# A change to a kernel

A Trainium2 kernel in raw Bass. Each change is traced through the code before it is run; then its result is given, and at the end why.

## The inputs

From the reference program:

~~~python
kernel_name = 'mk_gnn_resnorm_d1_gnn_r16_466f2a'
~~~

The reference program's inputs, by name, type and shape:

~~~text
x: float32 [3125, 128]
src: int32 [100000]
dst: int32 [100000]
edge_type_5: int32 [100000]
L0_gnn_W_Q: float32 [5, 8, 128, 16]
L0_gnn_W_K: float32 [5, 8, 128, 16]
L0_gnn_W_V: float32 [5, 8, 128, 16]
L0_gnn_attn_bias: float32 [5, 8]
L0_gnn_out_proj_w: float32 [128, 128]
L0_gnn_out_proj_b: float32 [128]
L0_gnn_ln_gamma: float32 [128]
L0_gnn_ln_beta: float32 [128]
~~~

## The kernel

This version passes the check below. Parts that the changes do not touch are left out, as marked.

~~~python
import concourse.bass as bass
from concourse import mybir
from contextlib import ExitStack
from dataclasses import dataclass, field
N = 3125
E = 100000
R = 5
H = 8
D = 16
C = 128
NB = 25
NQ = 196
HQ = 100
NQP = 2 * HQ
NT = 4 * NQ
KEYS = N * R
DUP_ROW = KEYS + 128
ROWS = 16128
QW = C + H
AW = C + H
NEG = -1.0e9
FAR = -1.0e30
LOW = -1.0e38
TINY = 2.0 ** -100
EPS = 1e-5
SPAN = 24
SLOTS = 64
KR = 15
OR = 4
AR = 4
MR = 3
PUT_M = range(1, 64)
PF = 3
POOL = 12000
COUNT = 21
STG = 4
G = 3
STREAM = 66
NW = STREAM
LASTW = NW - 1
QW512 = 512
GH = G * R * H
MROW = 641
# ... lines 44 to 47 left out
ALU = mybir.AluOpType
ACT = mybir.ActivationFunctionType
AX = mybir.AxisListType
def low_block(q):
    return max(16 * q - 30, 0) // 128
def last_block(q):
    return min((16 * q + 58) // 128, NB - 1)
def turn_of(m):
    if m < 192:
        return m // G, m % G
    if m < NQ:
        return 64 + (m - 192) // 2, (m - 192) % 2
    return STREAM, m - NQ
def quad_of(m):
    i, g = turn_of(m)
    return STREAM * g + i
def home(m):
    if m in (1, 2):
        return KR + m - 1
    if m >= NQ:
        return KR + m - NQ
    return m % KR
FIRST_Q = (0, 8, 16, 17)
def need(b):
    return min(m for m in range(NQ) if low_block(quad_of(m)) <= b <= last_block(quad_of(m)))
LATER_Q = sorted((b for b in range(NB) if b not in FIRST_Q), key=need)
QSTEPS = 7
# ... lines 75 to 77 left out
    def __init__(self, ap):
        self.ap = ap
        self.off = 0
    def take(self, shape, dt=F32, parts=128):
        n = 1
        for k in shape:
            n *= k
        words = n if dt not in (BF16,) else (n + 1) // 2
        a = self.ap[0:parts, self.off:self.off + words]
        self.off += words
        if dt != F32:
            a = a.bitcast(dt)
        names = "abcde"[:len(shape)]
        if len(shape) > 1:
            a = a.rearrange(f"p ({' '.join(names)}) -> p {' '.join(names)}",
                            **{m: k for m, k in zip(names, shape)})
        return a
def counts(steps):
    n, at = 0, {}
    for name, times in steps:
        n += times
        at[name] = n
    return at
END = 193
FRONT = [*range(192), 192, 194, 196, 193, 195, 197]
IN_RING, EARLY_HOT = 183, 192
LATE = 19
LATE_ROOTS = [(4, 1), (4, 2), (5, 1), (6, 1), (5, 2), (6, 2), (7, 1), (8, 1), (7, 2), (9, 1), (8, 2), (9, 2)]
def root_count(g, k):
    return 2 * g + k if g < 4 else 9 + LATE_ROOTS.index((g, k))
VSET = counts([
    ("fd", 1), ("same", 1), ("differ", 1), ("reset", 1), ("reld", 1), ("relm", 1), ("pad", 1), ("relk", 1),
    ("n0f", 1), ("n0m", 3), ("kbm", 1), ("v1", 1), ("v2", 1), ("v3", 1), ("v3r", 1), ("wqs", 1), ("negb", 1),
    ("kvi", 1), ("keyf", 1), ("reln", 1), ("ohl", NQ + 2 - EARLY_HOT), ("pen0", 1), ("pen1", 1), ("pen2", 1), ("sel", 1), ("pen", 1),
    ("v6", 1), ("v7", 1), ("v67", 1), ("tot", 1), ("tot1", 1), ("totr", 1), ("flag", 1),
    ("npid", 1), ("one", 1), ("eps", 1), ("tiny", 1), ("LW", 1), ("LX", 1), ("clamp", 1), ("aggT", 1), ("beb2", 1),
    ("eq0 0", 1), ("eb 0", 1), ("eh 0", 1), ("er 0", 1), ("em 0", 1), ("el 0", 1),
    ("eq0 1", 1), ("eb 1", 1), ("eh 1", 1), ("er 1", 1), ("em 1", 1), ("el 1", 1),
    ("eq0 2", 1), ("eb 2", 1), ("eh 2", 1), ("er 2", 1), ("em 2", 1), ("el 2", 1),
    ("eq0 3", 1), ("eb 3", 1), ("eh 3", 1), ("er 3", 1), ("em 3", 1), ("el 3", 1)])
def steps_of(bound):
    runs, q = [], 0
    while q < NQ:
        end = q
        while end < NQ and bound(end) == bound(q):
            end += 1
        runs.append((q, end, bound(q)))
        q = end
    return runs
LIMITS = [steps_of(lambda q: 128 * (last_block(q) + 1) - 26), steps_of(lambda q: 128 * low_block(q))]
PSET = counts([("id0", 1), ("id", 1), ("pid", 1), ("io32", 1), ("io5", 1), ("ones", 1),
               ("lims", len(LIMITS[0]) + len(LIMITS[1]))])
PIECES = ((0, 2), (2, 6), (6, 13), (13, NB))
X_IN = {4: 0, 8: 1, 12: 2, 16: 3, 20: 4}
X_ADD = {s + 6: k for s, k in X_IN.items()}
def runs(i, lo, hi, shift, size, *more):
    at = [t for t in range(lo + 1, hi) if (512 * i + t + shift) % size == 0 or t in more]
    ends = [lo, *at, hi]
    return list(zip(ends, ends[1:]))
def reach(i, kind):
    lo, hi = {"forward": (0, 512), "backward": (-64, 512), "shift": (-64, 448),
              "total": (-128, 448), "weigh": (-128, 384)}[kind]
    if i == 0:
        lo = 0
    if i == LASTW:
        hi = 576
    return lo, hi
RING = 2048
def forward_runs(i):
    return runs(i, *reach(i, "forward"), 0, 1024, 512)
def backward_runs(i):
    return runs(i, *reach(i, "backward"), 0, RING, 512)[::-1]
def shift_runs(i):
    return runs(i, *reach(i, "shift"), 0, 512)
def sum_runs(i):
    return runs(i, *reach(i, "shift"), 64, RING, 512)
def total_runs(i):
    return runs(i, *reach(i, "total"), 64, RING, 512)[::-1]
def norm_runs(i):
    return runs(i, *reach(i, "weigh"), 64, RING)
def weigh_runs(i):
    return runs(i, *reach(i, "weigh"), 0, RING)
FORWARD = counts([(i, len(forward_runs(i))) for i in range(NW)])
BACKWARD = counts([(i, len(backward_runs(i))) for i in range(NW)])
SHIFT = counts([(i, len(shift_runs(i))) for i in range(NW)])
SUM = counts([(i, len(sum_runs(i))) for i in range(NW)])
TOTAL = counts([(i, len(total_runs(i))) for i in range(NW)])
NORM = counts([(i, len(norm_runs(i))) for i in range(NW)])
WEIGH = counts([(i, len(weigh_runs(i))) for i in range(NW)])
# ... lines 167 to 180 left out
SIZES = (5, 5, 5, 4, 1, 1, 1, 1, 1, 1)
LAST_FRONTS = {186: 195, 187: 196, 188: 196, 189: 197, 190: 197, 191: 197,
               192: 199, 193: 199, 194: 200, 195: 200, 196: 201, 197: 201}
def collected_in(t):
    return t + 2 if t % 3 == 2 else t + 1
def added_in(t):
    return (collected_in(t) + 2) // 3 * 3
# ... lines 188 to 223 left out
def build(nc, x_t, x_b, w_kv, w_q, w_o, params, edges, natural, firsts, out):
    ctx = ExitStack()
    with ctx:
        def sb(name, shape, dt=F32):
            return ctx.enter_context(nc.sbuf_tensor(name, shape, dt))
        def ps(name, shape, dt=F32):
            return ctx.enter_context(nc.psum_tensor(name, shape, dt))
        def sem(name):
            return ctx.enter_context(nc.semaphore(name))
        def sems(name, n):
            return [sem(f"{name}{k}") for k in range(n)]
        KV = nc.dram_tensor("KVtab", [NB * 640, 2 * C], F32).ap()
        QT = nc.dram_tensor("Qtab", [NB * 640, QW], F32).ap()
        QF = nc.dram_tensor("Qfast", [NB * 640, 3 * C], BF16).ap()
        MX = nc.dram_tensor("MXtab", [ROWS, H], F32).ap()
        ACC = nc.dram_tensor("ACCtab", [ROWS, AW], F32).ap()
        RK = nc.dram_tensor("Ktab", [NQP, 512], BF16).ap()
        MT = nc.dram_tensor("Mtab", [NQP, 2 * MROW], BF16).ap()
# ... lines 242 to 246 left out
        aggT = sb("aggT", [128, NB * 128 + 32])
# ... lines 248 to 252 left out
        beb2 = sb("beb2", [128, C])
# ... lines 254 to 260 left out
        clamp = sb("clamp", [GH, 1])
        pid = sb("pid", [128, 1])
        io32 = sb("io32", [128, 32], BF16)
        n0m = sb("n0m", [1, NQ + 2], I32)
        kbm = sb("kbm", [1, NQ + 2], I32)
        flag = sb("flag", [1, 1], I32)
        pp = [ps(f"pp{i}", [128, 512]) for i in range(4)]
        LT = ps("LT", [128, 1536])
        pp += [LT[:, 0:512], LT[:, 512:1024], ps("pp6", [128, 512]), LT[:, 1024:1536]]
        put = LT[0:GH, 512:1536].bitcast(BF16).rearrange("p (e k) -> p e k", k=2)
        early = Region(pool[:, :])
        xT = early.take([NB * 128])
        W = early.take([2, R, C])
        stg = early.take([STG, R, 2 * C])
        relk = early.take([2, 512], BF16, HQ)
        mask = early.take([2, MROW, 2], BF16, HQ)
        assert early.off <= POOL
# ... lines 278 to 313 left out
        L = room.take([NT * H])
# ... lines 315 to 322 left out
        GX = room.take([H, 128])
        gmx = room.take([H])
        ex = room.take([H])
        EV = room.take([AW])
# ... lines 327 to 348 left out
        Xb = room.take([RING], parts=GH)
# ... lines 350 to 354 left out
        Tt = sb("Tt", [GH, 704])
        Yt = sb("Yt", [GH, 704])
        mk = sb("mk", [GH, MR, MROW, 2], BF16)
        carry = sb("carry", [GH, 64])
        av = sb("av", [128, AR, 4 * C])
        rkb = sb("rkb", [128, 3, 512], BF16)
        qwin = sb("qwin", [128, 2, 3 * C], BF16)
        xqT = sb("xqT", [128, 2, C])
        ohn = sb("ohn", [128, AR, 4, 32])
        ohl = sb("ohl", [128, NQ + 2 - EARLY_HOT, 4, 32])
        LW = sb("LW", [128, 3, 4, G, H])
        LX = sb("LX", [128, 4, G, H])
        LM = sb("LM", [128, 2, 4 * G, R, H])
        npid = sb("npid", [128, 1])
        one = sb("one", [128, 1])
        epst = sb("epst", [128, 1])
        tiny = sb("tiny", [128, 1])
# ... lines 372 to 374 left out
        vset, counted, pset = sem("vset"), sem("counted"), sem("pset")
# ... lines 376 to 392 left out
        kv_in = sems("kv_in", 6)
        rk_in, keys_dist, onehot = sems("rk_in", 3), sem("keys_dist"), sem("onehot")
        qwin_in, tq_stored, xq_in = sems("qwin_in", 3), sems("tq_stored", 2), sems("xq_in", 2)
        qsum, qcut = sem("qsum"), sem("qcut")
        q_expanded, q_times_k, logit = sem("q_expanded"), sem("q_times_k"), sem("logit")
        mask_in, spread_out, kept, turned = sems("mask_in", MR), sem("spread_out"), sem("kept"), sem("turned")
        masks_put, carried = sem("masks_put"), sem("carried")
        run_max, full_max, below, exped = sem("run_max"), sem("full_max"), sem("below"), sem("exped")
        run_sum, full_sum, logged, normed, weight = (
            sem("run_sum"), sem("full_sum"), sem("logged"), sem("normed"), sem("weight"))
        attn, nodes, weighed, collected, added = (
            sem("attn"), sem("nodes"), sem("weighed"), sem("collected"), sem("added"))
        late_x = sem("late_x")
# ... lines 406 to 410 left out
        plan = schedule()
        step_of = {o: k for k, v in plan.done.items() for o in v}
        def group(o):
            return [g for g, members in enumerate(plan.groups) if o in members][0]
        def quads_until(i):
            return len([m for m in range(NQ) if turn_of(m)[0] <= i])
        def collected_until(s):
            return sum(len(v) for k, v in plan.fronts.items() if collected_in(k) <= s)
        def added_until(s):
            return sum(len(v) for k, v in plan.fronts.items() if added_in(k) <= s)
        def parts(ap):
            return ap.rearrange("p (r c) -> p r c", c=C)
        def lift(e, b, to, w, r0, r1):
            return e.matmul(to, xT[:, b * 128:(b + 1) * 128],
                            w[:, r0:r1, :].rearrange("p r c -> p (r c)"), start=True, stop=True)
        def way(e):
            e.wait_ge(vset, VSET["flag"])
            reg = e.alloc_register("way")
            e.reg_load(reg, flag[0:1, 0:1])
            return e.snap(reg, min_val=0, max_val=1)
        def window(e, regs, table, k, scale, last):
            base = k - k % 8
            n = min(8, last - base)
            if k % 8 == 0:
                e.load(regs[:n], table[0:1, base:base + n])
            return e.snap(regs[k % 8], min_val=0, max_val=(N - 1) * scale)
        def at_ring(buf, i, lo, hi, shift):
            p = (512 * i + lo + shift) % RING
            return buf[:, p:p + hi - lo]
        def turned_at(i, lo, hi):
            return LT[0:GH, lo:hi] if lo >= 0 else carry[:, 64 + lo:64 + hi]
        def mask_at(i, kind, lo, hi, shift):
            if lo >= 512:
                i, lo, hi = i + 1, lo - 512, hi - 512
            return mk[:, i % MR, 128 + shift + lo:128 + shift + hi, 1 - kind]
        def bank_of(n):
            if n == 66:
                return pp[3][:, 96:192]
            return pp[{64: 2, 65: 3}.get(n, 6)][:, 0:96]
        def backward_mask(i, lo, hi):
            if i in PUT_M:
                return put[:, 128 + lo:128 + hi, 1]
            return mask_at(i, 0, lo, hi, 1)
        def sum_mask(i, lo, hi):
            if i in PUT_M:
                return put[:, 127 + lo:127 + hi, 0]
            return mask_at(i, 1, lo, hi, 0)
        def total_mask(i, lo, hi):
            if i in PUT_M:
                return put[:, 128 + lo:128 + hi, 0]
            return mask_at(i, 1, lo, hi, 1)
        def sums_at(f):
            if f < END - 12:
                k, bank = (f + 2) % 3, pp[0]
            elif f < END - 10:
                k, bank = f - END + 12, pp[1]
            else:
                k, bank = (f - END + 10) % 3, pp[(f - END + 10) // 3 % 2]
            return bank[:, 32 * k:32 * (k + 1)]
        def project_at(o):
            if o < LATE:
                k = plan.done[step_of[o]].index(o)
                return pp[0][:, 128 * (k + 1):128 * (k + 2)]
            return {19: pp[7][:, 0:128], 20: pp[5][:, 0:128], 21: pp[5][:, 128:256],
                    22: pp[7][:, 128:256], 23: pp[7][:, 256:384], 24: pp[5][:, 256:384]}[o]
        def hot_at(f):
            return ohn[:, f % AR, :, :] if f < EARLY_HOT else ohl[:, f - EARLY_HOT, :, :]
        def mark_nodes(e, f):
            q = quad_of(FRONT[f])
            return e.tensor_tensor(hot_at(f), reln[:, 4 * q:4 * q + 4, None].broadcast_to([128, 4, 32]),
                                   io32[:, None, :].broadcast_to([128, 4, 32]), ALU.is_equal)
        def weighed_at(f):
            if f >= IN_RING:
                return kv[:, home(FRONT[f]), :, 0:C]
            return av[:, f % AR, :].rearrange("p (j c) -> p j c", j=4)
        def sync_setup(e):
            for k in range(2):
# ... lines 488 to 513 left out
        def table_stored(e):
            for k in range(STG):
                e.wait_ge(kv_stored[k], 16 * len(range(k, NB, STG)))
        def early_made(e):
            e.wait_ge(vset, VSET["el 3"])
        def queries_stored(e):
            for n in range(len(FIRST_Q)):
                e.wait_ge(qf_stored[n], 16)
# ... lines 522 to 549 left out
            def load_keys(m):
                if m == 0:
                    e.wait_ge(rk_stored, 2 * 16)
                if m >= 3:
                    e.wait_ge(keys_dist, m - 2)
                q = quad_of(m)
                e.dma_start(rkb[:, m % 3, :], RK[q:q + 1, :].partition_broadcast(128)).then_inc(rk_in[m % 3], 16)
            def load_q(m):
                q = quad_of(m)
                for b in range(low_block(q), last_block(q) + 1):
                    if b in FIRST_Q:
                        e.wait_ge(qf_stored[FIRST_Q.index(b)], 16)
                    else:
                        n = LATER_Q.index(b)
                        e.wait_ge(tq_stored[n % 2], 16 * (n // 2 + 1))
                if m >= 2:
                    e.wait_ge(q_expanded, m - 1)
                e.dma_start(qwin[:, m % 2, :],
                            QF[bass.ds(window(e, kq, kbm, m, R, NQ), 128), :]).then_inc(qwin_in[m % 3], 16)
            def load_x(n):
                if n >= 2:
                    e.wait_ge(qsum, 6 * (n - 2) + 4)
                b = LATER_Q[n]
                e.dma_start(xqT[:, n % 2, :], x_t[:, b * 128:(b + 1) * 128]).then_inc(xq_in[n % 2], 16)
            def load_masks(i):
                if i == 0:
                    e.wait_ge(mt_stored, 2 * 16)
                if i >= MR:
                    e.wait_ge(full_sum, TOTAL[i - MR])
                for g in range(G):
                    q = STREAM * g + i
                    e.dma_start(mk[g * R * H:(g + 1) * R * H, i % MR, :, :].rearrange("p e k -> p (e k)"),
                                MT[q:q + 1, :].partition_broadcast(R * H)).then_inc(mask_in[i % MR], 16)
            def put_early(n):
                e.wait_ge(vset, VSET[f"el {n}"])
                q = FIRST_Q[n]
                e.dma_start(QF[q * 640:(q + 1) * 640, :].rearrange("(p r) c -> p (r c)", r=R),
                            eqb[:, n, :, :, :].rearrange("p r m c -> p (r m c)")).then_inc(qf_stored[n], 16)
# ... lines 588 to 629 left out
        def sync(e):
            sync_setup(e)
            with e.If(way(e)):
                sync_general(e)
            with e.Else():
                sync_fast(e)
                queries_stored(e)
            table_stored(e)
            e.wait_ge(rk_stored, 2 * 16)
            e.wait_ge(mt_stored, 2 * 16)
            e.wait_ge(clamp_in, G * 16)
# ... lines 641 to 655 left out
        def scalar_general(e):
# ... lines 657 to 665 left out
            for b in range(NB):
                for k in range(2):
                    e.wait_ge(gf_vec, 1 + 13 * b + (4 if k == 0 else 11))
                    e.activation(fsd[:, b % 2:b % 2 + 1], fmv[:, b % 2, 1:2], ACT.Sqrt,
                                 bias=feps[:, 0:1]).then_inc(gf_root, 1)
        def scalar_fast(e):
            def keys(m):
                e.wait_ge(rk_in[m % 3], 16 * (m // 3 + 1))
                if m >= 1:
                    e.wait_ge(onehot, m)
                else:
                    e.wait_ge(q_lift, len(FIRST_Q))
                    e.wait_ge(q4_lift, len(FIRST_Q))
                    table_stored(e)
                e.activation(ab[:, :], rkb[:, m % 3, :], ACT.Abs, bias=npid[:, 0:1]).then_inc(keys_dist, 1)
                e.wait_ge(keys_dist, m + 1)
                if m >= OR:
                    e.wait_ge(q_expanded, m - OR + 1)
                e.activation(ohr[:, m % OR, :], ab[:, :], ACT.Relu, bias=one[:, 0:1], scale=-1.0).then_inc(onehot, 1)
            def take_q(s):
                n, turn = divmod(s, QSTEPS)
                if turn < 6 and n < len(LATER_Q):
                    half, part = divmod(turn, 3)
                    r0, r1 = (0, 4) if half == 0 else (4, R)
                    e.wait_ge(qsum, 6 * n + turn + 1)
                    if n >= 1:
                        e.wait_ge(tq_stored[(n - 1) % 2], 16 * ((n - 1) // 2 + 1))
                    e.activation(stc[:, r0:r1, part, :], parts(pp[1][:, 0:(r1 - r0) * C]), ACT.Copy).then_inc(qcut, 1)
            def exp_shift(i):
                lo, hi = reach(i, "shift")
                e.wait_ge(below, SHIFT[i])
                if i >= 1:
                    e.wait_ge(run_sum, SUM[i - 1])
                e.activation(Et[:, 0:hi - lo], at_ring(Xb, i, lo, hi, 64), ACT.Exp, scale=-1.0).then_inc(exped, 1)
            def keep_turned(i):
                e.wait_ge(below, SHIFT[i])
                e.activation(carry[:, :], LT[0:GH, 448:512], ACT.Copy).then_inc(carried, 1)
            def put_masks(i):
                e.wait_ge(mask_in[i % MR], 48 * (i // MR + 1))
                e.wait_ge(full_sum, TOTAL[i - 1])
                e.activation(LT[0:GH, 512:1152], mk[:, i % MR, 1:641, :].rearrange("p e k -> p (e k)").bitcast(F32),
                             ACT.Copy).then_inc(masks_put, 1)
            def log_total(i):
                lo, hi = reach(i, "weigh")
                e.wait_ge(full_sum, TOTAL[i])
                e.activation(Tt[:, 0:hi - lo], Tt[:, 0:hi - lo], ACT.Ln, bias=tiny[0:GH, 0:1]).then_inc(logged, 1)
            def exp_weigh(i):
                lo, hi = reach(i, "weigh")
                e.wait_ge(normed, NORM[i])
                for a, b in weigh_runs(i):
                    if i >= 4:
                        e.wait_ge(attn, i - 3)
                    e.activation(at_ring(Wb, i, a, b, 0), Yt[:, a - lo:b - lo], ACT.Exp, scale=-1.0).then_inc(weight, 1)
            def root(g, k):
                lo, hi = plan.groups[g][0], plan.groups[g][-1] + 1
                y = sd[:, k - 1, lo % 10:(hi - 1) % 10 + 1]
                if k == 1:
                    e.wait_ge(mean1, 2 * hi)
                else:
                    e.wait_ge(mean2, hi)
                e.activation(y, mv[:, k - 1, lo % 10:(hi - 1) % 10 + 1, 1], ACT.Ln, bias=epst[:, 0:1]).then_inc(root_log, 1)
                e.wait_ge(root_log, root_count(g, k))
                e.activation(y, y, ACT.Exp, scale=-0.5).then_inc(root_done, 1)
            e.preload_act_table_set("natural_log_exp_and_others")
            keys(0)
            keys(1)
            for s in range(END):
                if s + 2 < NQ:
                    keys(s + 2)
                if s >= 1:
                    take_q(s - 1)
                if s in plan.shift:
                    exp_shift(plan.shift[s])
# ... lines 739 to 761 left out
        def scalar(e):
            scalar_setup(e)
            with e.If(way(e)):
                scalar_general(e)
            with e.Else():
                scalar_fast(e)
        def vector_setup(e):
# ... lines 769 to 802 left out
            e.tensor_scalar(wq[:, :, :], wq[:, :, :], 0.25, None, ALU.mult).then_inc(vset, 1)
            e.wait_ge(pset, PSET["id"])
            e.tensor_scalar(negb[:, :], ident[:, :], -1.0, None, ALU.mult).then_inc(vset, 1)
            e.wait_ge(edges_in, 3 * 16)
            e.scalar_tensor_tensor(kvi[:, :], est[:, 1, 0:NT], 5.0, est[:, 2, 0:NT], ALU.mult, ALU.add).then_inc(vset, 1)
            e.scalar_tensor_tensor(keyf[:, :], est[:, 0, 0:NT], 5.0, est[:, 2, 0:NT], ALU.mult, ALU.add).then_inc(vset, 1)
            e.tensor_tensor(reln[:, :].rearrange("p (q j) -> p q j", j=4),
                            est[:, 0, 0:4 * G * STREAM].rearrange("p (q j) -> p q j", j=4),
                            n0f[:, 0:G * STREAM, None].broadcast_to([128, G * STREAM, 4]), ALU.subtract).then_inc(vset, 1)
            e.wait_ge(vset, VSET["reln"])
            e.wait_ge(pset, PSET["io32"])
            for f in range(EARLY_HOT, NQ + 2):
                mark_nodes(e, f).then_inc(vset, 1)
            e.wait_ge(pset, PSET["io5"])
            e.memset(pen[:, NW, :, :, :], 0.0).then_inc(vset, 1)
            e.tensor_tensor(pen[:, 0:NW, :, :, :].rearrange("p i j g r -> p g (i j) r"),
                            est[:, 2, 0:4 * G * STREAM].rearrange("p (g t) -> p g t", g=G)[:, :, :, None].broadcast_to(
                                [128, G, 4 * STREAM, R]),
                            io5[:, None, None, :].broadcast_to([128, G, 4 * STREAM, R]), ALU.not_equal).then_inc(vset, 1)
            e.wait_ge(vset, VSET["pen0"])
            e.tensor_tensor(pen[:, NW, :, 0:2, :].rearrange("p j g r -> p g j r"),
                            est[:, 2, 4 * STREAM:12 * STREAM].rearrange("p (g t) -> p g t", g=2)[:, :, 0:4, None].broadcast_to(
                                [128, 2, 4, R]),
                            io5[:, None, None, :].broadcast_to([128, 2, 4, R]), ALU.not_equal).then_inc(vset, 1)
            e.tensor_reduce(sel[:, :, :], ident[0:GH, 0:GH].rearrange("p (g r h) -> p g h r", g=G, r=R), AX.X,
                            ALU.add).then_inc(vset, 1)
            e.wait_ge(vset, VSET["pen2"])
            e.tensor_scalar(pen[:, :, :, :, :], pen[:, :, :, :, :], FAR, None, ALU.mult).then_inc(vset, 1)
            e.wait_ge(pset, PSET["lims"])
            e.tensor_tensor(v196[0:1, 0, :], n0f[0:1, 0:NQ], lims[0:1, 0, :], ALU.is_gt).then_inc(vset, 1)
            e.tensor_tensor(v196[0:1, 1, :], n0f[0:1, 0:NQ], lims[0:1, 1, :], ALU.is_lt).then_inc(vset, 1)
# ... lines 834 to 842 left out
            e.tensor_scalar(flag[:, :], tot[0:1, 5:6], 0.0, None, ALU.is_gt).then_inc(vset, 1)
            e.wait_ge(pset, PSET["pid"])
            e.tensor_scalar(npid[:, :], pid[:, :], -1.0, None, ALU.mult).then_inc(vset, 1)
            e.memset(one[:, :], 1.0).then_inc(vset, 1)
            e.memset(epst[:, :], EPS).then_inc(vset, 1)
            e.memset(tiny[:, :], 1e-12).then_inc(vset, 1)
            e.memset(LW[:, :, :, :, :], 0.0).then_inc(vset, 1)
            e.memset(LX[:, :, :, :], 0.0).then_inc(vset, 1)
            e.wait_ge(clamp_in, G * 16)
            e.tensor_scalar(clamp[:, :], clamp[:, :], -1.0, NEG, ALU.mult, ALU.add).then_inc(vset, 1)
            e.memset(aggT[:, :], 0.0).then_inc(vset, 1)
            e.wait_ge(small_in, 2 * 16)
            e.tensor_tensor(beb2[:, :], beb[:, :], bob[:, :], ALU.subtract).then_inc(vset, 1)
            def early_queries(n):
                e.wait_ge(q_lift, n + 1)
# ... lines 858 to 871 left out
        def vector_general(e):
            KR_, LB0, LB1, TT = pp[0][:, 0:128], pp[1], pp[2], pp[3][:, 0:AW]
            e.wait_ge(pset, PSET["pid"])
            early_made(e)
            e.memset(fillm[:, :], NEG).then_inc(g_fill, 1)
# ... lines 877 to 990 left out
        def vector_fast(e):
            n0 = [e.alloc_register(f"n0{m}") for m in range(8)]
            def add(f):
                m = FRONT[f]
                lo, hi = (1, 32) if m in (1, 2) else (0, 1) if m >= NQ else (0, 32)
                to = aggT[:, bass.ds(window(e, n0, n0m, m, 1, NQ + 2), 32)][:, lo:hi]
                if f:
                    e.wait_ge(added, f)
                e.tensor_tensor(to, to, sums_at(f)[:, lo:hi], ALU.add).then_inc(added, 1)
            def residual(o):
                if o >= 10:
                    e.wait_ge(n2_done, o - 9)
                    e.wait_ge(out_put[o % 10], 16 * (o // 10))
                e.tensor_tensor(hb[:, o % 10, :], project_at(o), xs[:, plan.order[o], :], ALU.add).then_inc(resid, 1)
            def bias(k):
                e.wait_ge(xb_in[k], 16)
                e.tensor_tensor(xs[:, 5 * k:5 * k + 5, :], xs[:, 5 * k:5 * k + 5, :],
                                bob[:, None, :].broadcast_to([128, 5, C]), ALU.add).then_inc(x_ready, 1)
            def shift(i):
                base = reach(i, "backward")[0]
                e.wait_ge(full_max, BACKWARD[i])
                if i >= 1:
                    e.wait_ge(carried, i)
                if i >= 2:
                    e.wait_ge(normed, NORM[i - 2])
                for a, b in shift_runs(i):
                    e.scalar_tensor_tensor(at_ring(Xb, i, a, b, 64), Mt[:, a - base:b - base], clamp[:, 0:1],
                                           turned_at(i, a, b), ALU.max, ALU.subtract).then_inc(below, 1)
            def total(i):
                base = reach(i, "total")[0]
                e.wait_ge(run_sum, SUM[i])
                if i >= 1:
                    e.wait_ge(normed, NORM[i - 1])
                for k, (a, b) in enumerate(total_runs(i)):
                    if k:
                        e.wait_ge(full_sum, (TOTAL[i - 1] if i else 0) + k)
                    e.tensor_tensor_scan(
                        Tt[:, a - base:b - base][:, ::-1], total_mask(i, a, b)[:, ::-1],
                        at_ring(Sb, i, a, b, 64)[:, ::-1], 0.0 if k == 0 else Tt[:, b - base:b - base + 1],
                        ALU.mult, ALU.max).then_inc(full_sum, 1)
            def times_key(m):
                e.wait_ge(q_expanded, m + 1)
                e.wait_ge(kv_in[m % 6], 64 * (m // 6 + 1))
                if m >= 1:
                    e.wait_ge(logit, m)
                e.tensor_tensor(
                    prod[:, :].rearrange("p (j c) -> p j c", j=4),
                    pp[2 + m % 2][:, :].rearrange("p (j c) -> p j c", j=4),
                    kv[:, home(m), :, 0:C], ALU.mult).then_inc(q_times_k, 1)
            def logits(m):
                i, g = turn_of(m)
                e.wait_ge(q_times_k, m + 1)
                if i >= 3:
                    e.wait_ge(spread_out, i - 2)
                if i == 3:
                    e.wait_ge(kept, 1)
                e.tensor_reduce(LW[:, i % 3, :, g, :], prod[:, :].rearrange("p (j h d) -> p j h d", j=4, d=D),
                                AX.X, ALU.add).then_inc(logit, 1)
            def one_hot(f):
                if f >= AR:
                    e.wait_ge(collected, f - AR + 1)
                mark_nodes(e, f).then_inc(nodes, 1)
            def by_type(i, w, n):
                e.tensor_tensor(
                    LM[:, i % 2, :, :, :],
                    w.rearrange("p j g h -> p (j g) h")[:, :, None, :].broadcast_to([128, 12, R, H]),
                    pen[:, n, :, :, :].rearrange("p j g r -> p (j g) r")[:, :, :, None].broadcast_to([128, 12, R, H]),
                    ALU.add).then_inc(spread_out, 1)
            def masked(i):
                e.wait_ge(logit, quads_until(i))
                if i >= 2:
                    e.wait_ge(turned, i - 1)
                by_type(i, LW[:, i % 3, :, :, :], i)
                if i == 0:
                    e.tensor_copy(LX[:, :, 0:2, :], LW[:, 0, :, 1:3, :]).then_inc(kept, 1)
            def masked_again():
                e.wait_ge(kept, 1)
                e.wait_ge(turned, LASTW)
                by_type(LASTW + 1, LX, NW)
            def weigh(f):
                m = FRONT[f]
                i, g = turn_of(m)
                e.wait_ge(attn, i + 1 if i < LASTW else NW + 1)
                if f < IN_RING:
                    if f >= AR:
                        e.wait_ge(collected, f - AR + 1)
                else:
                    e.wait_ge(logit, min(m + 1, NQ))
                e.tensor_tensor(
                    weighed_at(f).rearrange("p j (h d) -> p j h d", d=D),
                    kv[:, home(m), :, C:2 * C].rearrange("p j (h d) -> p j h d", d=D),
                    bank_of(i)[:, 32 * g:32 * g + 32].rearrange("p (j h) -> p j h", j=4)[:, :, :, None].broadcast_to(
                        [128, 4, H, D]), ALU.mult).then_inc(weighed, 1)
            def norm_sum(i):
                base = reach(i, "weigh")[0]
                e.wait_ge(logged, i + 1)
                if i >= 1:
                    e.wait_ge(weight, WEIGH[i - 1])
                for a, b in norm_runs(i):
                    e.tensor_tensor(Yt[:, a - base:b - base], at_ring(Xb, i, a, b, 64), Tt[:, a - base:b - base],
                                    ALU.add).then_inc(normed, 1)
            def forward(i):
                e.wait_ge(turned, i + 1 if i < LASTW else i + 2)
                e.wait_ge(mask_in[i % MR], 48 * (i // MR + 1))
                if i == LASTW:
                    e.wait_ge(mask_in[(i + 1) % MR], 48 * ((i + 1) // MR + 1))
                if i >= 3:
                    e.wait_ge(full_max, BACKWARD[i - 3])
                for k, (a, b) in enumerate(forward_runs(i)):
                    if i or k:
                        e.wait_ge(run_max, (FORWARD[i - 1] if i else 0) + k)
                    e.tensor_tensor_scan(
                        at_ring(Fb, i, a, b, 0), mask_at(i, 0, a, b, 0), turned_at(i, a, b),
                        at_ring(Fb, i, a - 1, a, 0) if i or k else LOW, ALU.add, ALU.max).then_inc(run_max, 1)
            def backward(i):
                base = reach(i, "backward")[0]
                e.wait_ge(run_max, FORWARD[i])
                if i in PUT_M:
                    e.wait_ge(masks_put, i)
                if i >= 1:
                    e.wait_ge(below, SHIFT[i - 1])
                for k, (a, b) in enumerate(backward_runs(i)):
                    if k:
                        e.wait_ge(full_max, (BACKWARD[i - 1] if i else 0) + k)
                    e.tensor_tensor_scan(
                        Mt[:, a - base:b - base][:, ::-1], backward_mask(i, a, b)[:, ::-1],
                        at_ring(Fb, i, a, b, 0)[:, ::-1], LOW if k == 0 else Mt[:, b - base:b - base + 1],
                        ALU.add, ALU.max).then_inc(full_max, 1)
            def sums(i):
                base = reach(i, "shift")[0]
                e.wait_ge(exped, i + 1)
                if i >= 3:
                    e.wait_ge(full_sum, TOTAL[i - 3])
                for k, (a, b) in enumerate(sum_runs(i)):
                    if i or k:
                        e.wait_ge(run_sum, (SUM[i - 1] if i else 0) + k)
                    e.tensor_tensor_scan(
                        at_ring(Sb, i, a, b, 64), sum_mask(i, a, b), Et[:, a - base:b - base],
                        at_ring(Sb, i, a - 1, a, 64) if i or k else 0.0, ALU.mult, ALU.add).then_inc(run_sum, 1)
            def first_stats(o):
                e.wait_ge(resid, o + 1)
                if o:
                    e.wait_ge(mean1, 2 * o)
                e.bn_stats(st[:, 0, :], hb[:, o % 10, :]).then_inc(mean1, 1)
                e.wait_ge(mean1, 2 * o + 1)
                e.bn_aggr(mv[:, 0, o % 10, :], st[:, 0, :]).then_inc(mean1, 1)
            def scaled(o):
                y = hb[:, o % 10, :]
                e.wait_ge(root_done, root_count(group(o), 1))
                e.scalar_tensor_tensor(y, y, mv[:, 0, o % 10, 0:1], gab[:, :], ALU.subtract, ALU.mult).then_inc(n1_done, 1)
            def with_features(o):
                y = hb[:, o % 10, :]
                e.wait_ge(n1_done, o + 1)
                x = xs[:, plan.order[o], :]
                if o >= LATE:
                    e.wait_ge(late_x, o - LATE + 1)
                    x = x_late[:, o - LATE, :]
                e.scalar_tensor_tensor(y, y, sd[:, 0, o % 10:o % 10 + 1], x, ALU.mult, ALU.add).then_inc(g1_done, 1)
            def with_beta(o):
                y = hb[:, o % 10, :]
                e.wait_ge(g1_done, o + 1)
                e.tensor_tensor(y, y, beb2[:, :], ALU.add).then_inc(g2_done, 1)
            def second_stats(o):
                if o < LATE:
                    e.wait_ge(g2_done, o + 1)
                else:
                    e.wait_ge(g1_done, o + 1)
                if o:
                    e.wait_ge(mean2, o)
                e.bn_stats(st[:, 1, :], hb[:, o % 10, :]).then_inc(stat2, 1)
            def second_mean(o):
                e.wait_ge(stat2, o + 1)
                e.bn_aggr(mv[:, 1, o % 10, :], st[:, 1, :]).then_inc(mean2, 1)
            def result(o):
                m = o % 10
                e.wait_ge(root_done, root_count(group(o), 2))
                e.tensor_scalar(hb[:, m, :], hb[:, m, :], mv[:, 1, m, 0:1], sd[:, 1, m:m + 1], ALU.subtract,
                                ALU.mult).then_inc(n2_done, 1)
            for s in range(END):
                o = plan.norm1.get(s)
                if s in X_ADD:
                    bias(X_ADD[s])
                times_key(s)
                if s - 1 in plan.turn:
                    forward(plan.turn[s - 1])
                    backward(plan.turn[s - 1])
                if s in plan.total:
                    total(plan.total[s])
                if o is not None:
                    scaled(o)
# ... lines 1181 to 1335 left out
        def vector(e):
            vector_setup(e)
            with e.If(way(e)):
                vector_general(e)
            with e.Else():
                vector_fast(e)
# ... lines 1342 to 1406 left out
        def gpsimd(e):
            gpsimd_setup(e)
            with e.If(way(e)):
                gpsimd_general(e)
            with e.Else():
                gpsimd_fast(e)
        def projects_until(s):
            return sum(len(v) for k, v in plan.done.items() if k <= s)
# ... lines 1415 to 1448 left out
        def tensor_general(e):
# ... lines 1450 to 1462 left out
            with e.Fori(0, NT) as i:
                e.wait_ge(ga_vec, i * 21 + 1)
                e.matmul(KR_, gkc[:, 0:1].broadcast_to([128, 128]), ident[:, :], start=True, stop=True).then_inc(ga_mm, 1)
                e.wait_ge(ga_vec, i * 21 + 16)
                for h in range(H):
# ... lines 1468 to 1470 left out
            with e.Fori(0, NT) as i:
                e.wait_ge(gb_vec, i * 8 + 1)
                e.matmul(KR_, gkc[:, 0:1].broadcast_to([128, 128]), ident[:, :], start=True, stop=True).then_inc(gb_mm, 1)
                e.wait_ge(gb_vec, i * 8 + 7)
                e.matmul(TT, eq[:, :], EV[:, :], start=True, stop=True).then_inc(gb_mm, 1)
# ... lines 1476 to 1484 left out
        def tensor_fast(e):
            def queries(m):
                e.wait_ge(onehot, m + 1)
                e.wait_ge(qwin_in[m % 3], 16 * (m // 3 + 1))
                if m >= 2:
                    e.wait_ge(q_times_k, m - 1)
                for j in range(4):
                    for k in range(3):
                        last = e.matmul(pp[2 + m % 2][:, j * C:(j + 1) * C], ohr[:, m % OR, j * C:(j + 1) * C],
                                        qwin[:, m % 2, k * C:(k + 1) * C], start=(k == 0), stop=(k == 2))
                last.then_inc(q_expanded, 1)
            def turn(i, n):
                first = 512 * (i - min(i, LASTW))
                to = LT[0:GH, first:first + 4 * n].rearrange("p (n j) -> p n j", j=4)
                e.wait_ge(spread_out, i + 1)
                if i >= 1:
                    e.wait_ge(below, SHIFT[min(i, LASTW) - 1])
                    e.wait_ge(carried, min(i, LASTW))
                if i > LASTW:
                    e.wait_ge(full_sum, TOTAL[PUT_M[-1]])
                for j in range(4):
                    last = e.transpose(to[:, :, j],
                                       LM[0:n, i % 2, :, :, :].rearrange("p a r h -> p (a r h)")[:, j * GH:(j + 1) * GH],
                                       ident[0:n, 0:n])
                last.then_inc(turned, 1)
            def back(n):
                e.wait_ge(weight, WEIGH[min(n + 1, LASTW)])
                if n == 0:
                    e.wait_ge(vset, VSET["el 3"])
                elif n == 64:
                    e.wait_ge(q_times_k, NQ - 1)
                elif n >= 65:
                    e.wait_ge(q_times_k, NQ)
                else:
                    e.wait_ge(weighed, quads_until(n - 1))
                to = bank_of(n).rearrange("p (g j h) -> p g j h", g=G, j=4)
                p = 512 * n % RING
                m = 128 if n < 66 else 16
                for j in range(4):
                    last = e.matmul(to[0:m, :, j, :],
                                    Wb[:, p:p + 4 * m].rearrange("p (n j) -> p n j", j=4)[:, :, j],
                                    sel.rearrange("p g h -> p (g h)"), start=True, stop=True)
                last.then_inc(attn, 1)
            def collect(f):
                e.wait_ge(weighed, f + 1)
                if f < EARLY_HOT:
                    e.wait_ge(nodes, f + 1)
                else:
                    e.wait_ge(vset, VSET["ohl"])
                for j in range(4):
                    last = e.matmul(sums_at(f), weighed_at(f)[:, j, :], hot_at(f)[:, j, :],
                                    start=(j == 0), stop=(j == 3))
                last.then_inc(collected, 1)
            def project(o):
                b = plan.order[o]
                e.matmul(project_at(o), aggT[:, b * 128:(b + 1) * 128], woT[:, :], start=True,
                         stop=True).then_inc(projected, 1)
            def make_q(n, turn):
                half, part = divmod(turn, 3)
                r0, r1 = (0, 4) if half == 0 else (4, R)
                P = pp[1][:, 0:(r1 - r0) * C]
                if n or turn:
                    e.wait_ge(qcut, 6 * n + turn)
                if part == 0:
                    e.wait_ge(xq_in[n % 2], 16 * (n // 2 + 1))
                    e.matmul(P, xqT[:, n % 2, :], wq[:, r0:r1, :].rearrange("p r c -> p (r c)"), start=True,
                             stop=True).then_inc(qsum, 1)
                else:
                    e.matmul(parts(P), negb[:, :], stc[:, r0:r1, part - 1, :], start=False, stop=True,
                             skip_group_check=True).then_inc(qsum, 1)
            e.wait_ge(k_packed, NB)
            e.wait_ge(v_packed, NB)
            e.wait_ge(r4_packed, NB)
            e.wait_ge(small_in, 2 * 16)
            queries(0)
            for s in range(END):
                queries(s + 1)
                if s in plan.turn:
                    turn(plan.turn[s], 128)
                if s % 3 == 1 and added_until(s):
                    e.wait_ge(added, added_until(s))
                    if projects_until(s - 1):
                        e.wait_ge(resid, projects_until(s - 1))
                for d in plan.done.get(s, []):
                    project(d)
                for f in range(collected_until(s - 1), collected_until(s)):
                    collect(f)
                n, part = divmod(s, QSTEPS)
                if part < 6 and n < len(LATER_Q):
                    make_q(n, part)
                for i in plan.back.get(s, []):
                    back(i)
            queries(194)
            e.wait_ge(qcut, 6 * len(LATER_Q))
            collect(181)
            collect(182)
            queries(195)
# ... lines 1582 to 1594 left out
            e.wait_ge(added, 186)
            collect(189)
            collect(190)
            collect(191)
            e.wait_ge(added, 189)
            e.wait_ge(full_sum, TOTAL[63])
            project(19)
            e.wait_ge(added, 192)
            e.wait_ge(below, SHIFT[LASTW])
            project(20)
            project(21)
            back(64)
            back(65)
# ... lines 1608 to 1621 left out
        def tensor(e):
            tensor_setup(e)
            with e.If(way(e)):
                tensor_general(e)
            with e.Else():
                tensor_fast(e)
# ... lines 1628 to 1633 left out
def edge_tiles(a, fill):
    import numpy as np
    full = np.full(NQP * 512, fill, np.int32)
    full[:E] = a
    return full.reshape(NQP, 128, 4).transpose(1, 0, 2).reshape(128, 4 * NQP)
def quad_rows(a, lead, tail, head, fill):
    import numpy as np
    full = np.full(lead + NQP * 512 + tail, fill, np.int32)
    full[:lead] = head
    full[lead:lead + E] = a
    n = lead + 512 + tail
    rows = full[(np.arange(NQP) * 512)[:, None] + np.arange(n)[None, :]]
    return rows.reshape(2, HQ, n).transpose(1, 0, 2).reshape(HQ, 2 * n)
def kernel(**inputs):
# ... lines 1648 to 1650 left out
    def by_tile(a):
        return a.reshape(HQ, 2, 128, 4).transpose(0, 1, 3, 2).reshape(HQ, 1024)
    def by_type(w):
        return np.ascontiguousarray(inputs[w]).transpose(2, 0, 1, 3).reshape(C, R * C)
# ... lines 1655 to 1674 left out
    args = [nc.dram_tensor(n, a.shape, mybir.dt.from_np(a.dtype), kind="ExternalInput").ap() for n, a in arrays.items()]
    args.append(nc.dram_tensor("out_0", (N, C), F32, kind="ExternalOutput").ap())
# ... lines 1677 to 1680 left out
~~~

## The check

Each version is built for the chip and then run in the instruction-level simulator with its race detector on. The run must end, and the outputs must be finite and agree with the reference within bounds. A version can fail by a data race, a semaphore race, a deadlock, NaN or inf, wrong values, a read of memory that it has not written, or a refusal by the build. The simulator fills memory that was never written with NaN and refuses most reads of bytes that still belong to an earlier tile.

## Change 1, to the kernel above

~~~diff
--- before.py
+++ after.py
@@ -30,6 +30,7 @@
 AR = 4
 MR = 3
 PUT_M = range(1, 64)
+LOGS = 63
 PF = 3
 POOL = 12000
 COUNT = 21
@@ -110,7 +111,7 @@
     ("n0f", 1), ("n0m", 3), ("kbm", 1), ("v1", 1), ("v2", 1), ("v3", 1), ("v3r", 1), ("wqs", 1), ("negb", 1),
     ("kvi", 1), ("keyf", 1), ("reln", 1), ("ohl", NQ + 2 - EARLY_HOT), ("pen0", 1), ("pen1", 1), ("pen2", 1), ("sel", 1), ("pen", 1),
     ("v6", 1), ("v7", 1), ("v67", 1), ("tot", 1), ("tot1", 1), ("totr", 1), ("flag", 1),
-    ("npid", 1), ("one", 1), ("eps", 1), ("tiny", 1), ("LW", 1), ("LX", 1), ("clamp", 1), ("aggT", 1), ("beb2", 1),
+    ("npid", 1), ("one", 1), ("eps", 1), ("tiny", 1), ("LX", 1), ("clamp", 1), ("aggT", 1), ("beb2", 1),
     ("eq0 0", 1), ("eb 0", 1), ("eh 0", 1), ("er 0", 1), ("em 0", 1), ("el 0", 1),
     ("eq0 1", 1), ("eb 1", 1), ("eh 1", 1), ("er 1", 1), ("em 1", 1), ("el 1", 1),
     ("eq0 2", 1), ("eb 2", 1), ("eh 2", 1), ("er 2", 1), ("em 2", 1), ("el 2", 1),
@@ -268,6 +269,9 @@
         LT = ps("LT", [128, 1536])
         pp += [LT[:, 0:512], LT[:, 512:1024], ps("pp6", [128, 512]), LT[:, 1024:1536]]
         put = LT[0:GH, 512:1536].bitcast(BF16).rearrange("p (e k) -> p e k", k=2)
+        LW = LT[:, 1184:1472].rearrange("p (i j g h) -> p i j g h", i=3, j=4, g=G)
+        node32 = LT[:, 1472:1504]
+        logs = LT[0:GH, 0:512]
         early = Region(pool[:, :])
         xT = early.take([NB * 128])
         W = early.take([2, R, C])
@@ -362,7 +366,6 @@
         xqT = sb("xqT", [128, 2, C])
         ohn = sb("ohn", [128, AR, 4, 32])
         ohl = sb("ohl", [128, NQ + 2 - EARLY_HOT, 4, 32])
-        LW = sb("LW", [128, 3, 4, G, H])
         LX = sb("LX", [128, 4, G, H])
         LM = sb("LM", [128, 2, 4 * G, R, H])
         npid = sb("npid", [128, 1])
@@ -396,7 +399,7 @@
         qsum, qcut = sem("qsum"), sem("qcut")
         q_expanded, q_times_k, logit = sem("q_expanded"), sem("q_times_k"), sem("logit")
         mask_in, spread_out, kept, turned = sems("mask_in", MR), sem("spread_out"), sem("kept"), sem("turned")
-        masks_put, carried = sem("masks_put"), sem("carried")
+        masks_put, carried, node32_put = sem("masks_put"), sem("carried"), sem("node32_put")
         run_max, full_max, below, exped = sem("run_max"), sem("full_max"), sem("below"), sem("exped")
         run_sum, full_sum, logged, normed, weight = (
             sem("run_sum"), sem("full_sum"), sem("logged"), sem("normed"), sem("weight"))
@@ -475,10 +478,10 @@
                     22: pp[7][:, 128:256], 23: pp[7][:, 256:384], 24: pp[5][:, 256:384]}[o]
         def hot_at(f):
             return ohn[:, f % AR, :, :] if f < EARLY_HOT else ohl[:, f - EARLY_HOT, :, :]
-        def mark_nodes(e, f):
+        def mark_nodes(e, f, numbers):
             q = quad_of(FRONT[f])
             return e.tensor_tensor(hot_at(f), reln[:, 4 * q:4 * q + 4, None].broadcast_to([128, 4, 32]),
-                                   io32[:, None, :].broadcast_to([128, 4, 32]), ALU.is_equal)
+                                   numbers[:, None, :].broadcast_to([128, 4, 32]), ALU.is_equal)
         def weighed_at(f):
             if f >= IN_RING:
                 return kv[:, home(FRONT[f]), :, 0:C]
@@ -708,7 +711,12 @@
             def log_total(i):
                 lo, hi = reach(i, "weigh")
                 e.wait_ge(full_sum, TOTAL[i])
-                e.activation(Tt[:, 0:hi - lo], Tt[:, 0:hi - lo], ACT.Ln, bias=tiny[0:GH, 0:1]).then_inc(logged, 1)
+                to = Tt[:, 0:hi - lo]
+                if i < LOGS:
+                    e.wait_ge(below, SHIFT[i])
+                    e.wait_ge(carried, i + 1)
+                    to = logs[:, 0:hi - lo]
+                e.activation(to, Tt[:, 0:hi - lo], ACT.Ln, bias=tiny[0:GH, 0:1]).then_inc(logged, 1)
             def exp_weigh(i):
                 lo, hi = reach(i, "weigh")
                 e.wait_ge(normed, NORM[i])
@@ -727,6 +735,9 @@
                 e.wait_ge(root_log, root_count(g, k))
                 e.activation(y, y, ACT.Exp, scale=-0.5).then_inc(root_done, 1)
             e.preload_act_table_set("natural_log_exp_and_others")
+            early_made(e)
+            e.wait_ge(pset, PSET["io32"])
+            e.activation(node32, io32[:, :], ACT.Copy).then_inc(node32_put, 1)
             keys(0)
             keys(1)
             for s in range(END):
@@ -812,7 +823,7 @@
             e.wait_ge(vset, VSET["reln"])
             e.wait_ge(pset, PSET["io32"])
             for f in range(EARLY_HOT, NQ + 2):
-                mark_nodes(e, f).then_inc(vset, 1)
+                mark_nodes(e, f, io32).then_inc(vset, 1)
             e.wait_ge(pset, PSET["io5"])
             e.memset(pen[:, NW, :, :, :], 0.0).then_inc(vset, 1)
             e.tensor_tensor(pen[:, 0:NW, :, :, :].rearrange("p i j g r -> p g (i j) r"),
@@ -846,7 +857,6 @@
             e.memset(one[:, :], 1.0).then_inc(vset, 1)
             e.memset(epst[:, :], EPS).then_inc(vset, 1)
             e.memset(tiny[:, :], 1e-12).then_inc(vset, 1)
-            e.memset(LW[:, :, :, :, :], 0.0).then_inc(vset, 1)
             e.memset(LX[:, :, :, :], 0.0).then_inc(vset, 1)
             e.wait_ge(clamp_in, G * 16)
             e.tensor_scalar(clamp[:, :], clamp[:, :], -1.0, NEG, ALU.mult, ALU.add).then_inc(vset, 1)
@@ -1047,9 +1057,11 @@
                 e.tensor_reduce(LW[:, i % 3, :, g, :], prod[:, :].rearrange("p (j h d) -> p j h d", j=4, d=D),
                                 AX.X, ALU.add).then_inc(logit, 1)
             def one_hot(f):
+                if f == 0:
+                    e.wait_ge(node32_put, 1)
                 if f >= AR:
                     e.wait_ge(collected, f - AR + 1)
-                mark_nodes(e, f).then_inc(nodes, 1)
+                mark_nodes(e, f, node32).then_inc(nodes, 1)
             def by_type(i, w, n):
                 e.tensor_tensor(
                     LM[:, i % 2, :, :, :],
@@ -1086,8 +1098,9 @@
                 e.wait_ge(logged, i + 1)
                 if i >= 1:
                     e.wait_ge(weight, WEIGH[i - 1])
+                ln = logs if i < LOGS else Tt
                 for a, b in norm_runs(i):
-                    e.tensor_tensor(Yt[:, a - base:b - base], at_ring(Xb, i, a, b, 64), Tt[:, a - base:b - base],
+                    e.tensor_tensor(Yt[:, a - base:b - base], at_ring(Xb, i, a, b, 64), ln[:, a - base:b - base],
                                     ALU.add).then_inc(normed, 1)
             def forward(i):
                 e.wait_ge(turned, i + 1 if i < LASTW else i + 2)
@@ -1500,6 +1513,7 @@
                 if i >= 1:
                     e.wait_ge(below, SHIFT[min(i, LASTW) - 1])
                     e.wait_ge(carried, min(i, LASTW))
+                    e.wait_ge(normed, NORM[min(i, LOGS) - 1])
                 if i > LASTW:
                     e.wait_ge(full_sum, TOTAL[PUT_M[-1]])
                 for j in range(4):
@@ -1559,8 +1573,6 @@
             queries(0)
             for s in range(END):
                 queries(s + 1)
-                if s in plan.turn:
-                    turn(plan.turn[s], 128)
                 if s % 3 == 1 and added_until(s):
                     e.wait_ge(added, added_until(s))
                     if projects_until(s - 1):
@@ -1572,6 +1584,8 @@
                 n, part = divmod(s, QSTEPS)
                 if part < 6 and n < len(LATER_Q):
                     make_q(n, part)
+                if s in plan.turn:
+                    turn(plan.turn[s], 128)
                 for i in plan.back.get(s, []):
                     back(i)
             queries(194)
@@ -1598,6 +1612,8 @@
             collect(191)
             e.wait_ge(added, 189)
             e.wait_ge(full_sum, TOTAL[63])
+            e.wait_ge(spread_out, NW + 1)
+            e.wait_ge(nodes, EARLY_HOT)
             project(19)
             e.wait_ge(added, 192)
             e.wait_ge(below, SHIFT[LASTW])
~~~

### Trace

1. Hunks in diff order.
- `LOGS = 63` is new. `("LW", 1)` leaves the `vset` list, and the LW memset leaves `vector_setup`.
- `LW` moves from SBUF to `LT[:, 1184:1472]`. `node32` is `LT[:, 1472:1504]`, and `logs` is `LT[0:GH, 0:512]`.
- `node32_put` is a new semaphore, and `mark_nodes` takes `numbers`.
- `log_total` writes `logs` for i < 63, with waits on `below` and `carried`.
- ACT copies `io32` into `node32` before `keys(0)`.
- `one_hot` reads `node32`, and `norm_sum` reads `logs`.
- `turn` waits on `normed`, and its call moves after `make_q`.
- Before `project(19)`, PE waits on `spread_out` and `nodes`.

2. Layout. `LT` is 1536 fp32 words: bank A is 0..511 (pp[4]), bank B is 512..1023 (pp[5]) and bank C is 1024..1535 (pp[7]). LW has 3*4*3*8 = 288 words, so 1184..1471; node32 is 1472..1503. Both lie in bank C. `put_masks` writes `LT[0:GH, 512:1152]`, with GH = 120, so it covers all of B and words 1024..1151 of C, in all four quadrants. No bytes overlap LW, but bank C is shared.

3. Operand rules. `by_type` reads LW (PSUM) and `pen` (SBUF). `one_hot` reads `reln` (SBUF) and `node32` (PSUM). `norm_sum` reads Xb (SBUF) and `logs` (PSUM). Each has one PSUM tensor input. The new PSUM outputs are fp32, written by VectorE or ScalarE. These forms are legal, and GpSimd has no printed access to them.

4. Does the removed memset expose unwritten LW? Turn 0 takes m = 0, 1, 2, with g = 0, 1, 2 of slot 0, and `masked(0)` waits for `quads_until(0)` = 3 logits. A middle turn 30 has all three g of slot 0. Turn 64 has only g = 0, 1 of slot 1, where g = 2 is left from turn 61; turn 65 uses slot 2, with g = 2 left from turn 62. All were written. The `vset` entry and its increment leave together, so later counts still match.

5. `node32`: the fast-path ACT waits for `early_made` and `PSET["io32"]`, then copies 32 columns. `one_hot(0)` waits `node32_put` for 1, and later ones follow it on DVE. The setup calls pass `io32`, so they do not need it. The first logits cannot precede the copy: `times_key(0)` needs `q_expanded`, which needs `onehot`, from ACT after the copy. Closed by that chain.

6. `logs` bytes. `log_total(0)` writes 384 words; i = 30 writes 512; i = 62 writes 512. Readers of the turned data are `forward(i)` and `shift(i)`, finished at `below >= SHIFT[i]`, and `keep_turned(i)`, finished at `carried >= i + 1`. `norm_sum(i)` waits `logged`. The next PE write, `turn(i+1)`, waits `NORM[i]`. At i = 63 `turn` waits `NORM[62]`; for 64 and 65 it remains `NORM[62]`, which fits `LOGS = 63`. Bank A also has no overlapping engine access in this chain.

7. Does the new `normed` wait deadlock? `turn(i)` requires `norm_sum(i-1)`, which must come before `forward(i)` on DVE. `put_masks(i)` already makes total(i-1) precede `backward(i)`. PE has issued `queries(s+1)` and, after the move, the collects of step s before `turn`. The placement of `norm_sum` and the body of `schedule` are left out, so no cycle is shown by printed lines.

8. PE against the new bank C data at the end. `project(19)` writes pp[7][:, 0:128] = 1024..1151, while DVE could be reading LW or node32. The added waits `spread_out >= NW + 1` and `nodes >= EARLY_HOT` finish those DVE accesses, although `project(19)` shares no bytes with them. Closed for PE.

9. ACT against DVE in bank C is the remaining question. The writer on ACT:
`e.wait_ge(mask_in[i % MR], ...)`, `e.wait_ge(full_sum, TOTAL[i - 1])`, then the Copy into `LT[0:GH, 512:1152]`.
The writer on DVE: `logits(m)` waits `q_times_k`, `spread_out` and once `kept`, then reduces into LW. None of these waits names `masks_put`; only `backward(i)` waits for it.
Before the change, LW was SBUF and DVE's bank C accesses for the masks were bracketed by `masks_put` and `full_sum`.

10. Walk i = 1. DVE finishes `total(0)` in some step s, releasing `put_masks(1)`. `backward(1)` cannot finish without that copy and stands before `total` in each step, so it lies in step s+1 or later. The printed start of the step has `times_key`, forward, backward, total and `scaled`, with logits not among them. The per-step logits is therefore in the omitted tail, after total. With one key per step, a reduce into LW falls between `total(0)` and `backward(1)`, just when ACT may write words 1024..1151.

11. Can a transitive wait order it? `times_key(s)` implies `keys(s)` completed on ACT, but `put_masks(1)` waits for `total(0)`, which follows `times_key(s)` on DVE. That gives no edge from the copy to the reduce. In the other direction the ACT waits are `mask_in`, `full_sum`, `onehot`, `q_expanded`, `below` and similar; none is `logit`. `one_hot` reading node32 and `masked` reading LW have the same exposure. For i = 30 and i = 63 the same shape repeats. The exact tail and the ACT call site are left out.

12. Is this a fault with disjoint columns? The Trainium skill's PSUM page states that ScalarE and VectorE on one bank × quadrant collide even at disjoint columns, and that a colliding write is mostly dropped. Partitions 0..119 share every quadrant with LW's 128 partitions. Nothing printed separates them.

13. Weighing. Bytes, initialisation, operand rules and PE ordering close. The unclosed place is bank C, where `put_masks` on ACT meets `logits`, `one_hot` and `masked` on DVE. It arises first around turn 1, long before the tail. The uncertainty is whether an omitted line orders them, or whether the check counts an ACT–DVE bank meeting. The forecast is a bank conflict reported as a data race.

Verdict before the run: it fails with a data race (chance of passing: 42 in 100).

### Result

The version failed with a data race.

~~~text
PsumBankConflict: PSUM bank conflict (core 0): Activation WRITE(LT) and the earlier DVE WRITE(LT) both use PSUM bank 6, partitions 0-31, and nothing orders them: the earlier instruction is DVE instruction #91 and engine Activation is only synchronized with DVE instructions through #90.
Prior Instruction I-7578 : DVE TensorReduce wait:S[q_times_k]>=6 out=[dt.float32@LT_set+1296:[[1536, 128], [24, 4], [1, 8]]] in=[dt.float32@pool_set+1280:[[12000, 128], [16, 32], [1, 16]]] op=AluOpType.add axis=AxisListType.X  update:S[logit]++1
Current Instruction I-3544 : ACT Activation wait:S[full_sum]>=1 out=[dt.float32@LT_set+512:[[1536, 120], [1, 640]]] in=[dt.float32@mk_set+642:[[1923, 120], [1, 640]], 0, 1, 0] func=ActivationFunctionType.Copy  update:S[masks_put]++1
  Fil
~~~

## Trying a fix

Step 9 found this fault. `put_masks(1)` waits `full_sum>=1` and is ordered only through DVE #90. DVE #91, `logits(5)`, writes word 1296 = 1184 + 96 + 16 in the same bank. A repair must order such DVE accesses on both sides; `forward(i)` beside `backward(i)` does.

~~~diff
--- before.py
+++ after.py
@@ -696,4 +696,6 @@
                     e.activation(stc[:, r0:r1, part, :], parts(pp[1][:, 0:(r1 - r0) * C]), ACT.Copy).then_inc(qcut, 1)
             def exp_shift(i):
+                if i in PUT_M:
+                    fill_masks(i)
                 lo, hi = reach(i, "shift")
                 e.wait_ge(below, SHIFT[i])
@@ -705,6 +707,9 @@
                 e.activation(carry[:, :], LT[0:GH, 448:512], ACT.Copy).then_inc(carried, 1)
             def put_masks(i):
+                pass
+            def fill_masks(i):
                 e.wait_ge(mask_in[i % MR], 48 * (i // MR + 1))
                 e.wait_ge(full_sum, TOTAL[i - 1])
+                e.wait_ge(run_max, FORWARD[i])
                 e.activation(LT[0:GH, 512:1152], mk[:, i % MR, 1:641, :].rearrange("p e k -> p (e k)").bitcast(F32),
                              ACT.Copy).then_inc(masks_put, 1)
~~~

The copy starts after `forward(i)` and ends before `backward(i)`, so earlier uses of `LW` and `node32` are complete and later ones follow `masks_put`. The former call becomes empty; otherwise the longer wait would hold `take_q`, `make_q` and `turn`. `exp_shift(i)` already waits for `forward(i)` through `below`. The risk is a left-out ACT call before it that needs later DVE work, or a tail that separates forward and backward. Passing is somewhat more likely than not. Chance of passing: 66 in 100.

The patched version deadlocked.

~~~text
DeadlockException: Deadlock detected!
simulate(): machine quiescent with 6 timeline(s) still parked — deadlock:
  Core 0: DVE waits for ACT, ACT waits for DVE.
  The program has branches, so an instruction said to be still to come may never run.
  Core 0: DVE is stuck at I-13610 (EventSemaphore, just before kernel.py:1133): masks_put (Sem194) is 62 and must be >= 63. ACT I-6090 (Activation, kernel.py:714) would add 1, but comes 2 instructions after I-6086, where ACT is stuck.
  Core 0: ACT is stuck at I-6086 (Activation, kernel.py:707): below (Sem199) is 125 and must be >= 127. DVE I-13615 (TensorScalarPtr, kernel.py:1032) would add 1, but comes 3 instructions after I-13610, where DVE is stuck; 6 more instructions would add to it.
[cut]
~~~

### A second try, on top of the first

The bank message is gone, but the first patch fell short: it put the copy only before `exp_shift(i)`. `SHIFT[i]` is 1 + 2i, since window 0 has one run and each later one here two. `below` is 125 = `SHIFT[62]`, and ACT I-6086 needs 127 = `SHIFT[63]`; the copy, I-6090, comes two instructions later. In `exp_shift(63)` the copy precedes the `below` wait, so I-6086 is `keep_turned(63)`, likely called first in a left-out tail. DVE I-13610 needs `masks_put` 63 in `backward(63)`, while its I-13615 in `shift(63)` would feed ACT. A repair must issue the copy before whichever of `keep_turned(i)` and `exp_shift(i)` comes first, and only once, because `masks_put` counts one per window.

~~~diff
--- before.py
+++ after.py
@@ -704,9 +704,15 @@
                 e.activation(Et[:, 0:hi - lo], at_ring(Xb, i, lo, hi, 64), ACT.Exp, scale=-1.0).then_inc(exped, 1)
             def keep_turned(i):
+                if i in PUT_M:
+                    fill_masks(i)
                 e.wait_ge(below, SHIFT[i])
                 e.activation(carry[:, :], LT[0:GH, 448:512], ACT.Copy).then_inc(carried, 1)
             def put_masks(i):
                 pass
+            filled = set()
             def fill_masks(i):
+                if i in filled:
+                    return
+                filled.add(i)
                 e.wait_ge(mask_in[i % MR], 48 * (i // MR + 1))
                 e.wait_ge(full_sum, TOTAL[i - 1])
~~~

`keep_turned(63)` now issues the copy before its own `below` wait, and `exp_shift(63)` skips it, so `masks_put` reaches 63 exactly once. Both places wait for `shift(i)`, hence for `backward(i)`, so the copy is due before either wait. The order `forward(i)`, copy, `backward(i)` is unchanged. What remains is a fault in the left-out tail, such as the order of `masked_again` and the PE waits before `project(19)`, which no run has reached yet. Chance of passing: 77 in 100.

The patched version passed the check.

The run confirms that bank conflict and deadlock are both gone; it was not run on a chip. The patch cures the fault but orders more than needed: words 512 to 1023 lie outside `LW`'s bank, yet their copy too gives up overlap with `forward(i)`. Waits on `masks_put` before the DVE accesses after `total(i-1)` might also serve; whether they would deadlock rests on left-out call sites. "Each later one here two" is false: window 65 has three runs. Call order in left-out lines was guessed.

## Why change 1 failed

The deciding rule comes from the message: two engines may use one PSUM bank and partition group only if something orders them, and shared bytes are not needed. In the passing kernel `LW` was in SBUF, so the reduce did not touch the bank that the mask copy writes.

The first patch showed a second rule: a copy that another engine awaits must not stand behind a wait that only that other engine's work after its own wait can satisfy.

A chip would be harmed if the accesses overlapped in time (not run): the PSUM page of the Trainium skill says ScalarE with VectorE on one bank and quadrant raises `PSUM_COLLISION` even at disjoint columns, and colliding writes are mostly dropped.

The trace in hindsight. The forecast was right. Steps 9 to 12 decided it, and they hold: no wait joins `logits` to `put_masks`, and bank sharing counts though the columns differ.

Step 10 inferred, with the tail of the step left out, that the reduce stands after `total`; the message, with #91 beyond the synchronised #90, fits that. It also settles step 13's doubt whether the check counts an ACT and DVE meeting at disjoint columns.

Step 11 also named `one_hot` and `masked` as exposed. In the patched version the copy lies between `forward(i)` and `backward(i)`; where `one_hot` stands is left out, though that version passed. Step 7 rested on the unseen `schedule`. The patched version keeps the `normed` wait in `turn` and ends, so that wait brings no deadlock there; the deadlock of the first try came from where its patch put the copy.

To carry over. When a buffer moves from SBUF into spare columns of a PSUM bank, list every engine that already accesses that bank and quadrant, and check that every new access is ordered, before or after, against each access there by another engine, directly or through a chain of waits, even where no bytes overlap. In a loop this means against the uses that come before it and those that come after it.
